# A change to a kernel

A Trainium2 kernel in raw Bass. Each change is traced through the code before it is run; then its result is given, and at the end why.

## The inputs

From the reference program:

~~~python
kernel_name = 'mk_adj_ffn_d2_adj_r2_97bfe7'
~~~

The reference program's inputs, by name, type and shape:

~~~text
x: float32 [32, 256, 128]
adj: float32 [256, 256]
L0_gnn_W1: float32 [256, 128]
L0_gnn_b1: float32 [256]
L0_gnn_g1: float32 [256]
L0_gnn_be1: float32 [256]
L0_gnn_W2: float32 [128, 256]
L0_gnn_b2: float32 [128]
L0_gnn_g2: float32 [128]
L0_gnn_be2: float32 [128]
L0_ffn_Wr: float32 [128, 8]
L0_ffn_br: float32 [8]
L0_ffn_ln_g: float32 [8, 128]
L0_ffn_ln_b: float32 [8, 128]
L0_ffn_W1: float32 [8, 128, 512]
L0_ffn_b1: float32 [8, 512]
L0_ffn_W2: float32 [8, 512, 128]
L0_ffn_b2: float32 [8, 128]
L1_gnn_Wg0: float32 [128, 128]
L1_gnn_bg0: float32 [128]
L1_gnn_Wg1: float32 [128, 128]
L1_gnn_bg1: float32 [128]
L1_gnn_Wih: float32 [4, 512, 128]
L1_gnn_Whh: float32 [4, 512, 128]
L1_gnn_bih: float32 [4, 512]
L1_gnn_bhh: float32 [4, 512]
L1_ffn_Wg: float32 [128, 8]
L1_ffn_bg: float32 [8]
L1_ffn_W1: float32 [8, 128, 512]
L1_ffn_b1: float32 [8, 512]
L1_ffn_W2: float32 [8, 512, 128]
L1_ffn_b2: float32 [8, 128]
~~~

## The kernel

This version passes the check below. Parts that the changes do not touch are left out, as marked.

~~~python
# ... lines 1 to 3 stand in the diff
F32 = mybir.dt.float32
F16 = mybir.dt.float16
BF16 = mybir.dt.bfloat16
I32 = mybir.dt.int32
ALU = mybir.AluOpType
ACT = mybir.ActivationFunctionType
AX = mybir.AxisListType
P = 128
B, T, D = 32, 256, 128
N = B * T
NT = N // P
E, H = 8, 512
HT = H // P
TOP_K = 2
EPS = 1e-5
# ... lines 19 to 30 left out
SC = 256.0
UNSC = 1.0 / (SC * SC)
HSC = 16.0
# ... lines 34 to 42 left out
class Chain:
    def __init__(self, eng, sem):
        self.eng, self.sem, self.base, self.k, self.i, self.per, self.each = eng, sem, 0, 0, None, 0, 0
    def now(self):
        return self.base + self.k if self.i is None else self.base + self.i * self.each + self.k
    def mark(self, ins):
        self.k += 1
        ins.then_inc(self.sem, 1)
    def wait(self):
        self.eng.wait_ge(self.sem, self.now())
    def link(self, ins):
        self.mark(ins)
        self.wait()
    def enter(self, i, per, step=1):
        assert per % step == 0
        self.base, self.k, self.i, self.per, self.each = self.base + self.k, 0, i, per, per // step
    def leave(self, count):
        assert self.k == self.per, (self.k, self.per)
        self.base, self.k, self.i = self.base + self.per * count, 0, None
def default_plan():
    return [("A",), ("P", 0, 0), ("W",), ("P", 0, 1), ("X", 0, 0), ("P", 0, 2), ("X", 0, 1), ("P", 0, 3), ("X", 0, 2),
            ("C", 0), ("P", 1, 0), ("X", 0, 3), ("C", 1), ("P", 1, 1), ("X", 1, 0), ("C", 2), ("P", 1, 2),
            ("X", 1, 1), ("C", 3), ("P", 1, 3), ("X", 1, 2), ("X", 1, 3)]
def graph_moe_kernel(nc, x, adj, L0_gnn_W1, L0_gnn_b1, L0_gnn_g1, L0_gnn_be1, L0_gnn_W2, L0_gnn_b2, L0_gnn_g2,
                     L0_gnn_be2, L0_ffn_Wr, L0_ffn_br, L0_ffn_ln_g, L0_ffn_ln_b, L0_ffn_W1, L0_ffn_b1, L0_ffn_W2,
                     L0_ffn_b2, L1_gnn_Wg0, L1_gnn_bg0, L1_gnn_Wg1, L1_gnn_bg1, L1_gnn_Wih, L1_gnn_Whh, L1_gnn_bih,
                     L1_gnn_bhh, L1_ffn_Wg, L1_ffn_bg, L1_ffn_W1, L1_ffn_b1, L1_ffn_W2, L1_ffn_b2, out, plan=None,
                     dump=False):
    plan = plan or default_plan()
    x_t = x.rearrange("b (h p) d -> p (b h) d", p=P)
    out_t = out.rearrange("b (h p) d -> p (b h) d", p=P)
    fW1 = (L0_ffn_W1, L1_ffn_W1)
    fW2 = (L0_ffn_W2, L1_ffn_W2)
    prep_order = [s[1:] for s in plan if s[0] == "P"]
    expert_order = [s[1:] for s in plan if s[0] == "X"]
    routed_with = {k + 1: s[1:] for k, s in enumerate(plan[:-1]) if s[0] == "P" and plan[k + 1][0] == "X"
                   and s[1:] != plan[k + 1][1:]}
    pool_order = []
    for s in plan:
        if s[0] == "P":
            pool_order.append(("scatter",) + s[1:])
        if s[0] == "X":
            pool_order.append(("gather",) + s[1:])
    with ExitStack() as ctx:
        def sb(name, shape, dt=F32):
            return ctx.enter_context(nc.sbuf_tensor(name, shape, dt))
        def sem(name):
            return ctx.enter_context(nc.semaphore(name))
# ... lines 91 to 94 left out
        xt = sb("x_tok", [P, NT, D])
        hid = sb("hid", [P, 2, N])
        o2T = hid[:, 0, :]
        taken = [0, 0]
        def carve(half, n):
            a = taken[half]
            taken[half] += n
            assert taken[half] <= N, taken
            return hid[:, half, a:a + n]
# ... lines 104 to 123 left out
        Wr = sb("Wr", [P, 2, E])
        Wrhl = sb("Wrhl", [P, 2, 2, E], F16)
# ... lines 126 to 190 left out
        hT, gate, cell, hcur, xl, zT, h1T, u2 = [], [], [], [], [], [], [], []
        for _ in range(2):
            hT.append(carve(0, QT * P).bitcast(F16).rearrange("p (s n) -> p s n", s=2))
            g4 = carve(0, 4 * 512)
            ch2 = carve(0, 2 * 512)
            gate.append(g4.rearrange("p (k n) -> p k n", k=4))
# ... lines 197 to 207 left out
        s_par = sem("s_par")
# ... lines 209 to 270 left out
        s_out = sem("s_out")
# ... lines 272 to 278 left out
        c_w0 = sem("c_w0")
        c_hp = sem("c_hp")
        c_h1 = sem("c_h1")
        c_u = sem("c_u")
        c_u2 = sem("c_u2")
        c_g = sem("c_g")
        c_hr = sem("c_hr")
        c_hh = sem("c_hh")
        c_hT = sem("c_hT")
        c_gp = [sem(f"c_gp{a}") for a in range(2)]
        c_ga = [sem(f"c_ga{a}") for a in range(2)]
        c_c = [sem(f"c_cell{a}") for a in range(2)]
        c_tc = [sem(f"c_tc{a}") for a in range(2)]
        c_h = [sem(f"c_hs{a}") for a in range(2)]
        c_bk = sem("c_bk")
        c_x3 = sem("c_x3")
        d_ch = sem("d_ch")
        a_ch = sem("a_ch")
        step = {k: sem(f"step_{k}") for k in ("pe", "act", "dve")}
        block = ctx.enter_context(nc.Block())
        def begin_step(eng, me, k):
            if k > 0 and False:
                for other in step:
                    if other != me:
                        eng.wait_ge(step[other], k)
        def end_step(eng, me):
            eng.drain().then_inc(step[me], 1)
        def lstm_half(k, low):
            return wihT[:, k, low, :] if k < SKIP else whhT[:, k - SKIP, low, :]
        def lstm_bank(k):
            return (6, 7, 0, 1, 2, 3)[k % 6]
        def by_parity(m, i, q):
            return 8 * i + (16 * (m * ((NBLK + 1 - q) // 2) + 1) - 8 * q)
        def half_of_weights(e, k, low):
            if k == 0:
                return (W1l if low else W1h)[:, bass.ds(e, 1), :, :].rearrange("p a t c -> p (a t) c")
            return W2hl[:, bass.ds(e, 1), :, low, :].rearrange("p a t c -> p (a t) c")
        def expert_registers(eng, who):
            return [eng.alloc_register(f"{who}_expert{q}") for q in range(2)]
        def load_expert_id(eng, regs, q, inst, i):
            eng.load(regs[q], ids[0:1, inst, bass.ds(i, 1)])
        def expert_id(eng, regs, q):
            return eng.snap(regs[q], min_val=0, max_val=E - 1)
        PAR_DMAS = 9
        ZFILLS = 2 * -(-SLOTS // (4 * P))
        W_IN = ("C", 1)
        @block.sync
        def _(sp):
            par = [0]
            for q in range(2):
                sp.sem_inc(s_yo[q], 16)
            def load(dst, src):
                par[0] += 1
                sp.dma_start(dst, src).then_inc(s_par, 16)
            sp.dma_start(adj_n, adj.rearrange("(t p) m -> p t m", p=P)).then_inc(s_adj, 16)
            sp.dma_start(xt[:, 0:GT, :], x_t[:, 0:GT, :]).then_inc(s_xin[0], 16)
            sp.dma_start(gw1, L0_gnn_W1.rearrange("(t p) d -> p t d", p=P)).then_inc(s_gw, 16)
            sp.dma_start(gw2, L0_gnn_W2).then_inc(s_gw, 16)
            sp.dma_start(bg0b[:, :], L1_gnn_bg0.partition_broadcast(P)).then_inc(s_gw, 16)
            nrows = 0
            for r, src in ((R_FB1[0], L0_ffn_b1.rearrange("e (t p) -> (e t) p", p=P)),
                           (R_FB1[1], L1_ffn_b1.rearrange("e (t p) -> (e t) p", p=P)),
# ... lines 341 to 348 left out
                           (R_BHH, L1_gnn_bhh.rearrange("s (t p) -> (s t) p", p=P))):
                sp.dma_start(rows[r:r + src.shape[0], :], src).then_inc(s_rows, 16)
                nrows += 1
            assert nrows == 12
            for k in range(1, G):
                sp.dma_start(xt[:, k * GT:(k + 1) * GT, :], x_t[:, k * GT:(k + 1) * GT, :]).then_inc(s_xin[k], 16)
            load(Wr[:, 0, :], L0_ffn_Wr)
            load(Wr[:, 1, :], L1_ffn_Wg)
            load(brb[:, 0, :], L0_ffn_br.partition_broadcast(P))
            load(brb[:, 1, :], L1_ffn_bg.partition_broadcast(P))
# ... lines 359 to 362 left out
            load(eb2[1][:, :, :], L1_ffn_b2.partition_broadcast(P))
            assert par[0] == PAR_DMAS
            def load_lstm(k):
                src = L1_gnn_Wih[k] if k < SKIP else L1_gnn_Whh[k - SKIP + 1]
                sp.dma_start(lstm_raw[k], src.rearrange("(t p) d -> p t d", p=P)).then_inc(s_lraw[k], 16)
            def load_expert(l, e, bufs):
                n = E * l + e
                for k in range(2):
                    if not (isinstance(e, int) and n == 0):
                        sp.wait_ge(s_wl, 2 * n - 1 + k)
                        if l == 0 and k == 0:
                            sp.wait_ge(s_fold, n)
                    src = fW1[l] if k == 0 else fW2[l].rearrange("e (t p) d -> e p t d", p=P)
                    if k == 0:
                        sp.dma_start(bufs[0], src[bass.ds(e, 1)].rearrange("a p h -> (a p) h")).then_inc(s_wst[0], 16)
                    else:
                        sp.dma_start(bufs[1].rearrange("p (t d) -> p t d", d=D),
                                     src[bass.ds(e, 1)].rearrange("a p t d -> (a p) t d")).then_inc(s_wst[1], 16)
            load_expert(0, 0, wstage)
            with sp.Fori(1, E) as e:
                load_expert(0, e, wstage)
            sp.wait_ge(s_bn2, 1)
            for k in range(NLSTM):
                load_lstm(k)
            def experts(m, inst):
                n_s = prep_order.index(inst)
                sp.wait_ge(s_sc[n_s % 2], 16 * GT * TOP_K * (n_s // 2 + 1))
                src = slots_in[n_s % 2].rearrange("(b p h) d -> b p h d", p=P, h=2)
                dst = slots_out[inst].rearrange("(b p h) d -> b p h d", p=P, h=2)
                def load_block(i, par):
                    sp.dma_start(xrow[par], src[bass.ds(i, 1)].rearrange("a p h d -> (a p) h d"))\
                      .then_inc(s_xr[par], 16)
                def store_block(i, par):
                    sp.wait_ge(s_y, i + (m * NBLK + 1))
                    sp.dma_start(dst[bass.ds(i, 1)].rearrange("a p h d -> (a p) h d"), yb_out[par])\
                      .then_inc(s_yo[par], 16)
                load_block(0, 0)
                load_block(1, 1)
                for i in range(4):
                    sp.wait_ge(s_T, m * NBLK + i + 1)
                    load_block(i + 2, i % 2)
                    if i == 3:
                        store_block(0, 0)
                with sp.Fori(4, NBLK - 3, 2) as i:
                    for q in range(2):
                        sp.wait_ge(s_T, i + (m * NBLK + q + 1))
                        load_block(i + (q + 2), q)
                        store_block(i + (q - 3), 1 - q)
                sp.wait_ge(s_T, m * NBLK + NBLK - 2)
                load_block(NBLK - 1, 0)
                for i in range(NBLK - 6, NBLK):
                    store_block(i, i % 2)
            done1 = 0
            m = 0
            for s in plan:
                if s == W_IN:
                    with sp.Fori(0, E) as e:
                        load_expert(1, e, wstage1)
                if s[0] == "X":
                    experts(m, s[1:])
                    m += 1
            for mm, (l, g) in enumerate(expert_order):
                for c in range(GT // 4 if l == 1 else 0):
                    sp.wait_ge(s_cb, mm * (GT // 4) + c + 1)
                    t = g * GT + 4 * c
                    sp.dma_start(out_t[:, t:t + 4, :], xt[:, t:t + 4, :]).then_inc(s_out, 16)
                    done1 += 1
            if dump:
                for k in step:
                    sp.wait_ge(step[k], len(plan))
                sp.dma_start(out_t, xt[:, :, :]).then_inc(s_out, 16)
                done1 += 1
            sp.wait_ge(s_out, 16 * done1)
            for q in range(2):
                sp.wait_ge(s_yo[q], 16 * m * ((NBLK + 1 - q) // 2) + 16)
        @block.gpsimd
        def _(pool):
            pool.memset(ident[:, :], 0.0).then_inc(s_cst, 1)
            pool.memset(tri[:, :], 1.0).then_inc(s_cst, 1)
            pool.memset(ones[:, :], 1.0).then_inc(s_cst, 1)
            pool.memset(one8[:, :], 1.0).then_inc(s_cst, 1)
            pool.memset(ej_mask[:, :], 1.0).then_inc(s_cst, 1)
            pool.iota(desc[:, :], [[-1, E]], base=E, channel_multiplier=0,
                      allow_small_or_imprecise_dtypes=True).then_inc(s_cst, 1)
            pool.iota(k_blk[:, :], [[BLK, KMAX]], base=0, channel_multiplier=0,
                      allow_small_or_imprecise_dtypes=True).then_inc(s_cst, 1)
            pool.iota(iota_b[:, :], [[1, NBLK]], base=0, channel_multiplier=0,
                      allow_small_or_imprecise_dtypes=True).then_inc(s_cst, 1)
            pool.memset(ident16[:, :], 0.0).then_inc(s_cst, 1)
            pool.memset(zero[:, :], 0.0).then_inc(s_zero, 1)
# ... lines 453 to 471 left out
            for what, l, g in pool_order:
# ... lines 473 to 483 left out
                else:
# ... lines 485 to 496 left out
                    for c in range(GT // 4 if m < len(expert_order) - 1 else 0):
                        pool.wait_ge(s_ga[c], 16 * 4 * TOP_K * (m + 1))
                        c4 = slice(4 * c, 4 * c + 4)
                        v = xt[:, g * GT + 4 * c:g * GT + 4 * c + 4, :]
# ... lines 501 to 509 left out
        def _(pe):
# ... lines 511 to 599 left out
            def prep(n, l, g):
# ... lines 601 to 615 left out
                for c in range(GT // 4):
                    pe.wait_ge(s_ltl, n * (GT // 4) + c + 1)
                    for t in range(4):
                        o = ps[:, 4, (4 * c + t) * 2 * E:(4 * c + t + 1) * 2 * E]
                        mm(o, lxT[c % 2][:, t * P:(t + 1) * P], Wrhl[:, l, :, :].rearrange("p k e -> p (k e)"),
                           start=True, stop=False)
                        last = mm(o[:, 0:E], lxT[c % 2][:, (4 + t) * P:(5 + t) * P], Wrhl[:, l, 0, :],
# ... lines 623 to 629 left out
            def experts(m, l, g, routed):
                inst = G * l + g
                lo = m * NBLK
                def transposes(i, q):
                    pe.wait_ge(s_xr[q], by_parity(m, i, q))
                    for half in range(2):
                        for h in range(2):
                            last = pe.transpose(xT[q][:, half * BLK + h * P:half * BLK + (h + 1) * P],
                                                xrow[q][:, h, half * D:(half + 1) * D], ident16[:, :])
# ... lines 639 to 669 left out
                if routed is not None:
# ... lines 671 to 690 left out
            def graph1(g):
# ... lines 692 to 719 left out
                            last = mm(ps[:, 4 * a + 2 + b // 2, (b % 2) * T:(b % 2 + 1) * T], u2[a][:, 2 * b + k, :],
                                      adjT[:, k, :], start=(k == 0), stop=(k == 1))
                        if b % 2:
                            last.then_inc(c_g, 1)
                NS = len(LSTM_STEPS)
                lo = g * GATES_PER_QUAD
                seen = [0, 0]
                for k, (p, s, half) in enumerate(LSTM_STEPS):
                    gates = (0, 2, 3) if s == 0 else (0, 2, 1, 3)
                    nw = T // p
                    nb = 2 if p == 1 else 4
                    w = nb * nw
                    for a in range(2):
                        hv = hT[a].rearrange("p s (b t) -> p s b t", b=4)
# ... lines 734 to 740 stand in the diff
                        for gt in gates:
                            o = ps[:, 4 * a + gt, 0:w]
                            wi = wihT[:, p - 1, :, gt * P:(gt + 1) * P]
                            mm(o, wi[:, 0, :], xin[:, 0], start=True, stop=False)
                            mm(o, wi[:, 0, :], xin[:, 1], start=False, stop=False)
                            mm_ = mm(o, wi[:, 1, :], xin[:, 0], start=False, stop=(s == 0))
                            if s > 0:
                                if gt == gates[0]:
                                    pe.wait_ge(c_h[a], g * NS + k)
                                wh = whhT[:, p - 2, :, gt * P:(gt + 1) * P]
                                mm(o, wh[:, 0, :], hcur[a][:, 0, 0:w], start=False, stop=False)
                                mm(o, wh[:, 0, :], hcur[a][:, 1, 0:w], start=False, stop=False)
                                mm_ = mm(o, wh[:, 1, :], hcur[a][:, 0, 0:w], start=False, stop=True)
                            mm_.then_inc(c_gp[a], 1)
                            seen[a] += 1
                for a in range(2):
                    pe.wait_ge(c_h[a], (g + 1) * NS)
                    pe.wait_ge(c_ga[a], lo + seen[a])
                    for h in range(2):
                        for t in range(4):
                            for k in range(2):
                                last = mm(ps[:, 4 * a + h, t * P:(t + 1) * P],
                                          hT[a][:, k, (4 * h + t) * P:(4 * h + t + 1) * P], ident16[:, :],
                                          start=(k == 0), stop=(k == 1))
                        last.then_inc(c_bk, 1)
            m = 0
            for k, s in enumerate(plan):
                begin_step(pe, "pe", k)
                if s[0] == "A":
                    setup()
                    graph0()
                elif s[0] == "W":
                    lstm_weights()
                elif s[0] == "P":
                    n = prep_order.index(s[1:])
                    prep(n, *s[1:])
                    if k + 1 not in routed_with:
                        count_selected(n)
                elif s[0] == "X":
                    experts(m, *s[1:], prep_order.index(routed_with[k]) if k in routed_with else None)
                    m += 1
                elif s[0] == "C":
                    graph1(s[1])
                end_step(pe, "pe")
        @block.scalar
        def _(act):
            regs = expert_registers(act, "act")
            ch = Chain(act, a_ch)
            roots = [0]
            def warm(func):
                act.activation(act_scratch[:, 1:2], act_scratch[:, 0:1], func)
            def root(dst, src, scale, bias):
                roots[0] += 1
                act.wait_ge(s_need, roots[0])
                act.activation(dst, src, ACT.Sqrt, bias=bias, scale=scale).then_inc(s_asq, 1)
            def ln_root(ntiles):
                root(stat[:, 4, 0:ntiles], stat[:, 3, 0:ntiles], 1.0, 0.0)
            def high_half(l, e, k, bufs):
                act.wait_ge(s_wst[k], 16 * (E * l + e + 1))
                dst = half_of_weights(e, k, 0)
                scale = lng_s[:, bass.ds(e, 1)] if l == 0 and k == 0 else SC
                act.activation(dst, bufs[k].rearrange("p (t c) -> p t c", t=HT), ACT.Copy, scale=scale)\
# ... lines 803 to 856 left out
            def lstm_weights():
                for k in range(NLSTM):
                    act.wait_ge(s_wT, k + 1)
                    act.activation(lstm_half(k, 0), bank(lstm_bank(k)), ACT.Copy, scale=SC).then_inc(s_wc, 1)
            def prep(n, l, g):
# ... lines 862 to 873 left out
                for t in range(GT):
                    if t % 4 >= 2:
                        last = act.activation(lnx[:, t, :], xt[:, g * GT + t, :], ACT.Identity,
# ... lines 877 to 883 left out
                for c in range(GT // 4):
# ... lines 885 to 887 left out
                    act.activation(lxT[c % 2][:, 0:4 * P], bank(c), ACT.Copy, scale=SC).then_inc(s_ltc, 1)
# ... lines 889 to 892 left out
                    else:
                        last = act.activation(lnh[n % 2][:, 4 * c:4 * c + 4, 0:D], lnx[:, 4 * c:4 * c + 4, :],
                                              ACT.Copy, scale=SC)
# ... lines 896 to 899 left out
            def experts(m, l, g, routed):
                inst = G * l + g
                lo = m * NBLK
                def gelu(i, q):
                    load_expert_id(act, regs, q, inst, i)
                    e = expert_id(act, regs, q)
                    for hp in range(2):
# ... lines 907 to 916 left out
                        ch.link(last)
                        act.activation(hh[q][:, 2 * hp:2 * hp + 2, :].rearrange("p t n -> p (t n)"),
                                       hf[:, hp * 2 * BLK:(hp + 1) * 2 * BLK], ACT.Copy, scale=SC).then_inc(s_gl, 1)
# ... lines 920 to 922 left out
                with act.Fori(2, NBLK - 1, 2) as i:
                    ch.enter(i - 2, 2, 2)
                    gelu(i, 0)
                    gelu(i + 1, 1)
                    ch.leave(NBLK // 2 - 1)
                gelu(NBLK - 1, 0)
                if routed is not None:
                    weight_exponentials(routed)
            def graph1(g):
# ... lines 932 to 937 left out
                for a in range(2):
                    act.wait_ge(c_rs, n + a + 1)
                    for t in range(1, QT, 2):
                        j = a * QT + t
                        last = act.activation(xl[a][:, t, :], xt[:, n * QT + j, :], ACT.Identity,
# ... lines 943 to 954 left out
                for a in range(2):
                    for h in range(2):
                        act.wait_ge(c_g, 2 * (n + a) + h + 1)
                        v = h1T[a][:, h * 512:(h + 1) * 512]
                        act.activation(v, bank(4 * a + 2 + h), ACT.Relu, scale=HSC).then_inc(c_hr, 1)
                        act.wait_ge(c_hr, 2 * (n + a) + h + 1)
                        act.activation(hT[a][:, 0, h * 512:(h + 1) * 512], v, ACT.Copy).then_inc(c_hh, 1)
# ... lines 962 to 964 left out
                for k, (p, s, half) in enumerate(LSTM_STEPS):
                    gates = (0, 2, 3) if s == 0 else (0, 2, 1, 3)
                    w = (T // p) * (2 if p == 1 else 4)
                    for a in range(2):
                        if k > 0:
                            act.wait_ge(c_h[a], g * NS + k)
                        for gt in gates:
                            seen[a] += 1
                            act.wait_ge(c_gp[a], lo + seen[a])
                            act.activation(gate[a][:, gt, 0:w], ps[:, 4 * a + gt, 0:w],
                                           ACT.Tanh if gt == 2 else ACT.Sigmoid, scale=1.0 / (SC * HSC),
                                           bias=bsum[:, (p - 1) * 4 + gt:(p - 1) * 4 + gt + 1]).then_inc(c_ga[a], 1)
                        act.wait_ge(c_c[a], g * NS + k + 1)
                        act.activation(gate[a][:, 2, 0:w], cell[a][:, 0:w], ACT.Tanh).then_inc(c_tc[a], 1)
                        e = k - 2
                        if ("C", g) == W_IN and 0 <= e < E:
                            high_half(1, e, a, wstage1)
            m = 0
            for k, s in enumerate(plan):
                begin_step(act, "act", k)
                if s[0] == "A":
                    setup_and_graph0()
                elif s[0] == "W":
                    lstm_weights()
                elif s[0] == "P":
                    n = prep_order.index(s[1:])
                    prep(n, *s[1:])
                    if k + 1 not in routed_with:
                        weight_exponentials(n)
                elif s[0] == "X":
                    experts(m, *s[1:], prep_order.index(routed_with[k]) if k in routed_with else None)
                    m += 1
                elif s[0] == "C":
                    graph1(s[1])
                end_step(act, "act")
        @block.vector
        def _(dve):
            regs = expert_registers(dve, "dve")
            ch = Chain(dve, d_ch)
            link, mark = ch.link, ch.mark
            tt, ts, stt = dve.tensor_tensor, dve.tensor_scalar, dve.scalar_tensor_tensor
            nroot = [0]
            def root():
                nroot[0] += 1
                dve.wait_ge(s_asq, nroot[0])
            def tile_stats(t0, nt):
                for t in range(nt):
                    last = dve.bn_stats(st[:, t, :], xt[:, bass.ds(t0 + t, 1), :].rearrange("p a d -> p (a d)"))
                link(last)
            def ln_variance(nt):
                s = lambda k: stat[:, k, 0:nt]
                mark(tt(s(0), st[:, 0:nt, 1], st[:, 0:nt, 4], ALU.add))
                mark(tt(s(1), st[:, 0:nt, 1], st[:, 0:nt, 4], ALU.subtract))
                link(tt(s(2), st[:, 0:nt, 2], st[:, 0:nt, 5], ALU.add))
                mark(ts(s(0), s(0), 0.5, None, ALU.mult))
                link(tt(s(1), s(1), s(1), ALU.mult))
                link(stt(s(3), s(1), D / 4.0, s(2), ALU.mult, ALU.add))
            def ln_stats(nt):
                s = lambda k: stat[:, k, 0:nt]
                ln_variance(nt)
                ts(s(3), s(3), 1.0 / D, EPS, ALU.mult, ALU.add).then_inc(s_need, 1)
                root()
                link(dve.reciprocal(s(5), s(4)))
            def layer_stats(k):
# ... lines 1029 to 1031 left out
                mark(dve.tensor_copy(stat_all[:, 0, k * GT:(k + 1) * GT], stat[:, 0, 0:GT]))
                link(dve.tensor_copy(stat_all[:, 1, k * GT:(k + 1) * GT], stat[:, 5, 0:GT]))
            def setup():
# ... lines 1035 to 1039 left out
                mark(dve.tensor_copy(adj_i, adj_n))
                link(dve.tensor_copy(adj_it, ps0))
                for t in range(2):
                    d = slice(t * P, (t + 1) * P)
                    mark(tt(adj_i[:, t, d], adj_i[:, t, d], ident[:, :], ALU.add))
                    mark(tt(adj_it[:, t, d], adj_it[:, t, d], ident[:, :], ALU.add))
                ch.wait()
                for t in range(2):
                    mark(tt(ahatT[:, 0, t * P:(t + 1) * P], adj_i[:, t, t * P:(t + 1) * P], ident[:, :], ALU.mult))
                mark(dve.reduce_sum(deg[:, 0, :], adj_i, axis=AX.X))
                mark(dve.reduce_sum(deg[:, 1, :], adj_it, axis=AX.X))
                ch.wait()
                link(dve.reduce_sum(deg[:, 2, :], ahatT[:, 0, :].rearrange("p (t m) -> p t m", t=2), axis=AX.X))
                link(tt(deg[:, 3, :], deg[:, 0, :], deg[:, 1, :], ALU.add))
                tt(deg[:, 3, :], deg[:, 3, :], deg[:, 2, :], ALU.subtract).then_inc(s_need, 1)
                root()
                link(dve.reciprocal(deg[:, 5, :], deg[:, 4, :]))
                mark(ts(adj_i[:, 0, :], adj_i[:, 0, :], deg[:, 5, 0:1], None, ALU.mult))
                ch.wait()
                ts(adj_i[:, 1, :], adj_i[:, 1, :], deg[:, 5, 1:2], None, ALU.mult).then_inc(s_ev, 1)
# ... lines 1060 to 1063 left out
                mark(ts(lng_s[:, :], vec[:, R_LNG:R_LNG + E], SC, None, ALU.mult))
                mark(tt(bsum[:, :], vec[:, R_BIH:R_BIH + 16], vec[:, R_BHH:R_BHH + 16], ALU.add))
                dve.wait_ge(s_tr, 3)
                mark(dve.tensor_copy(w1T, ps[:, 2, 0:GH]))
# ... lines 1068 to 1071 left out
                ch.wait()
                ts(ahatT[:, 0, :], ps[:, 4, 0:T], deg[:, 5, 0:1], None, ALU.mult)
                ts(ahatT[:, 1, :], ps[:, 4, T:2 * T], deg[:, 5, 1:2], None, ALU.mult).then_inc(s_ev, 1)
            def normalise_into(dst, j_of, nt):
                for t in range(nt):
                    last = ts(dst(t), j_of(t), stat[:, 0, t:t + 1], stat[:, 5, t:t + 1], ALU.subtract, ALU.mult)
                return last
            def graph0():
                def normalise(c, q):
                    if not (isinstance(c, int) and c < 2):
                        dve.wait_ge(s_agg, c - 1)
                    for t in range(4):
                        j = c * 4 + t
                        last = ts(xn[q][:, t, :], xt[:, bass.ds(j, 1), :].rearrange("p a d -> p (a d)"),
                                  stat_all[:, 0, bass.ds(j, 1)], stat_all[:, 1, bass.ds(j, 1)],
                                  ALU.subtract, ALU.mult)
                    last.then_inc(s_xn, 1)
                def stats1(c):
                    dve.wait_ge(s_h1c, 2 * c + 2)
                    for o in range(2):
                        last = dve.bn_stats(bnst[:, o, bass.ds(c, 1), :].rearrange("p a s -> p (a s)"),
                                            hid[:, o, bass.ds(c * 512, 512)])
                    mark(last)
                def pair(j):
                    for q in range(2):
                        normalise(2 * j + q + 2, q)
                        stats1(2 * j + q)
# ... lines 1099 to 1107 stand in the diff
                pair(1)
                layer_stats(3)
                with dve.Fori(2, NCH // 2 - 1) as j:
                    ch.enter(j - 2, 2)
                    pair(j)
                    ch.leave(NCH // 2 - 3)
                stats1(NCH - 2)
                stats1(NCH - 1)
                for k in range(2):
                    low_half(0, E - 1, k, wstage)
                expert_bias()
                ch.wait()
                for o in range(2):
                    mark(dve.bn_aggr(bnag[:, o, :], bnst[:, o, :, :].rearrange("p c s -> p (c s)")))
                ch.wait()
                ts(bnag[:, :, 1], bnag[:, :, 1], EPS, None, ALU.add).then_inc(s_need, 1)
                root()
                link(dve.reciprocal(bn1s[:, :], bnag[:, :, 1]))
# ... lines 1126 to 1131 stand in the diff
                        c = 2 * j + q
                        dve.wait_ge(s_o2, c + 1)
                        ts(o2T[:, bass.ds(c * 512, 512)], bank(6 + q), vec[:, R_B2:R_B2 + 1], None, ALU.add)\
                            .then_inc(s_o2c, 1)
                        dve.wait_ge(s_o2c, c + 1)
                        last = dve.bn_stats(bnst[:, 0, bass.ds(c, 1), :].rearrange("p a s -> p (a s)"),
                                            o2T[:, bass.ds(c * 512, 512)])
                        mark(last)
                    ch.leave(NCH // 2)
                ch.wait()
                link(dve.bn_aggr(bnag[:, 0, :], bnst[:, 0, :, :].rearrange("p c s -> p (c s)")))
                ts(bnag[:, 0, 1:2], bnag[:, 0, 1:2], EPS, None, ALU.add).then_inc(s_need, 1)
                root()
                link(dve.reciprocal(bn2s[:, :], bnag[:, 0, 1:2]))
                link(tt(bn2s[:, :], bn2s[:, :], vec[:, R_G2:R_G2 + 1], ALU.mult))
                link(tt(bn2t[:, :], bnag[:, 0, 0:1], bn2s[:, :], ALU.mult))
                tt(bn2t[:, :], vec[:, R_BE2:R_BE2 + 1], bn2t[:, :], ALU.subtract).then_inc(s_bn2, 1)
            def low_half(l, e, k, bufs):
                dve.wait_ge(s_wh, 2 * (E * l + e) + k + 1)
                scale = lng_s[:, bass.ds(e, 1)] if l == 0 and k == 0 else SC
                stt(half_of_weights(e, k, 1), bufs[k].rearrange("p (t c) -> p t c", t=HT), scale,
                    half_of_weights(e, k, 0), ALU.mult, ALU.subtract).then_inc(s_wl, 1)
            def expert_bias():
                dve.wait_ge(s_fold, E)
                mark(tt(eb1[:, 0, :], ps[:, 6, 0:E * HT], vec[:, R_FB1[0]:R_FB1[0] + E * HT], ALU.add))
                mark(dve.tensor_copy(eb1[:, 1, :], vec[:, R_FB1[1]:R_FB1[1] + E * HT]))
# ... lines 1158 to 1161 left out
            def lstm_weights():
                for k in range(NLSTM):
                    dve.wait_ge(s_wc, k + 1)
                    stt(lstm_half(k, 1), bank(lstm_bank(k)), SC, lstm_half(k, 0), ALU.mult, ALU.subtract)\
# ... lines 1166 to 1168 left out
            def prep(n, l, g):
                t0 = g * GT
                if l == 0:
                    for c in range(GT // 4):
                        dve.wait_ge(s_yt, g * (GT // 4) + c + 1)
                        v = xt[:, t0 + 4 * c:t0 + 4 * c + 4, :].rearrange("p t d -> p (t d)")
# ... lines 1175 to 1179 left out
                ts(z(6), z(3), 1.0 / D, EPS, ALU.mult, ALU.add).then_inc(s_need, 1)
                root()
                link(dve.reciprocal(z(5), z(4)))
                stt(z(1), z(0), -1.0, z(5), ALU.mult, ALU.mult).then_inc(s_rs, 1)
                if l == 0:
                    link(tt(z(7), z(5), z(5), ALU.mult))
                    link(tt(z(7), z(7), z(3), ALU.mult))
                    ts(z(7), z(7), 1.0 / D, EPS, ALU.mult, ALU.add).then_inc(s_need, 1)
                for t in range(GT):
                    if t % 4 < 2:
                        last = ts(lnx[:, t, :], xt[:, t0 + t, :], z(0)[:, t:t + 1], z(5)[:, t:t + 1],
                                  ALU.subtract, ALU.mult)
                    if t % 4 == 1:
                        last.then_inc(s_lx, 1)
                if l == 0:
                    root()
                    link(dve.reciprocal(z(7), z(7)))
                    ts(z(7), z(7), SC, None, ALU.mult).then_inc(s_xe, 1)
                    dve.wait_ge(s_xe, g + 1)
                for c in range(GT // 4):
                    dve.wait_ge(s_ltc, n * (GT // 4) + c + 1)
                    stt(lxT[c % 2][:, 4 * P:8 * P], bank(c), SC, lxT[c % 2][:, 0:4 * P], ALU.mult, ALU.subtract)\
# ... lines 1202 to 1204 left out
                    if l == 0:
                        for t in range(4 * c, 4 * c + 4):
                            mark(stt(v[:, t, D:2 * D], lnx[:, t, :], z(7)[:, t:t + 1], v[:, t, 0:D],
                                     ALU.mult, ALU.subtract))
                    else:
                        c4 = slice(4 * c, 4 * c + 4)
                        mark(stt(v[:, c4, D:2 * D], lnx[:, c4, :], SC, v[:, c4, 0:D], ALU.mult, ALU.subtract))
# ... lines 1212 to 1215 left out
                link(stt(L, sm, UNSC, mid(brb[:, l, :], GT), ALU.mult, ALU.add))
            def select():
                for k, oh in ((0, oh1), (1, oh2)):
# ... lines 1219 to 1223 left out
                    if k == 0:
                        link(stt(L, oh, -3.0e38, L, ALU.mult, ALU.add))
                tt(M16[:, :, :], oh1, oh2, ALU.add).then_inc(s_m, 1)
                tt(r(2), r(1), r(0), ALU.subtract).then_inc(s_exn, 1)
            def take_counts(n):
                dve.wait_ge(s_cnt, n + 1)
                mark(dve.tensor_copy(sm, ps[:, 5, 0:GT * E].rearrange("p (t e) -> p t e", e=E)))
                mark(dve.tensor_copy(ejt[:, :, :], ps[:, 5, 128:128 + GT * E].rearrange("p (t e) -> p e t", e=E)))
            def place_experts(inst):
                ch.wait()
                f = lambda z: z[:, :, :].rearrange("p e t -> p (e t)")
                link(dve.tensor_tensor_scan(f(ejc), ej_mask[:, :], f(ejt), 0.0, ALU.mult, ALU.add))
                mark(tt(ejt[:, :, :], ejc[:, :, :], ejt[:, :, :], ALU.subtract))
# ... lines 1237 to 1239 left out
                link(tt(r8[:, 2, :], r8[:, 1, :], r8[:, 0, :], ALU.subtract))
                mark(ts(r8[:, 2, :], r8[:, 2, :], float(BLK), None, ALU.mult))
                link(tt(geb[:, :, :], bc(iota_b[:, :], E - 1), mid(r8[0:1, 1, 0:E - 1], NBLK), ALU.is_ge))
                with nc.allow_low_precision(reason="counts are small integers"):
                    mark(dve.reduce_sum(ids[0:1, inst, 0:NBLK], geb[:, :, :], axis=AX.X))
            def place_tokens(inst):
                link(tt(sm, sm, ejt[:, :, :].rearrange("p e t -> p t e"), ALU.add))
                link(tt(sm, sm, mid(r8[:, 2, :], GT), ALU.add))
                for k, (oh, b) in enumerate(((oh1, ra), (oh2, rb))):
                    mark(tt(b, oh, sm, ALU.mult))
                ch.wait()
# ... lines 1251 to 1254 left out
            def weights(n, inst):
                dve.wait_ge(s_exd, n + 1)
                link(ts(r(4), r(2), 1.0, None, ALU.add))
# ... lines 1258 to 1265 left out
            def experts(m, l, g, routed):
                inst = G * l + g
                lo = m * NBLK
                if routed is not None:
# ... lines 1270 to 1273 left out
                def hidden_high(i, q):
                    dve.wait_ge(s_gl, 2 * i + (2 * lo + 1))
                    ts(hh[q][:, 0:2, :].rearrange("p t n -> p (t n)"), hf[:, 0:2 * BLK], SC, None, ALU.mult)\
                        .then_inc(s_hh, 1)
                def hidden_low(i, q, hp):
# ... lines 1279 to 1283 left out
                    stt(f(hl), hf[:, hp * 2 * BLK:(hp + 1) * 2 * BLK], SC, f(hh), ALU.mult, ALU.subtract)\
                        .then_inc(s_hl, 1)
                def result(i, q):
# ... lines 1287 to 1291 left out
                    stt(yb_out[q], sums[:, :, 0, :], UNSC, eb2[l][:, bass.ds(e, 1), :].to_broadcast([P, 2, D]),
                        ALU.mult, ALU.add).then_inc(s_yh, 1)
                    dve.wait_ge(s_yh, i + (lo + 1))
                    stt(yb_out[q], sums[:, :, 1, :], UNSC, yb_out[q], ALU.mult, ALU.add).then_inc(s_y, 1)
                take(0, 0)
                take(1, 1)
                if routed is not None:
# ... lines 1299 to 1305 left out
                if routed is not None:
# ... lines 1307 to 1310 left out
                for i in (2, 3):
# ... lines 1312 to 1316 left out
                    if routed is not None:
# ... lines 1318 to 1332 left out
                if routed is not None:
                    weights(n_r, inst_r)
                result(NBLK - 1, 0)
            def graph1(g):
# ... lines 1337 to 1341 left out
                for a in range(2):
                    r = slice(a * QT, (a + 1) * QT)
                    ts(stat[:, 3, r], stat[:, 3, r], 1.0 / D, EPS, ALU.mult, ALU.add).then_inc(c_need, 1)
                for a in range(2):
                    r = slice(a * QT, (a + 1) * QT)
                    dve.wait_ge(c_rt, n + a + 1)
                    link(dve.reciprocal(stat[:, 5, r], stat[:, 4, r]))
                    stt(stat[:, 1, r], stat[:, 0, r], -1.0, stat[:, 5, r], ALU.mult, ALU.mult).then_inc(c_rs, 1)
                    for t in range(0, QT, 2):
                        j = a * QT + t
                        last = ts(xl[a][:, t, :], xt[:, n * QT + j, :], stat[:, 0, j:j + 1], stat[:, 5, j:j + 1],
                                  ALU.subtract, ALU.mult)
                    last.then_inc(c_xl, 1)
                for a in range(2):
                    for h in range(2):
                        dve.wait_ge(c_w0, 2 * (n + a) + h + 1)
                        tt(h1T[a][:, h * 512:(h + 1) * 512].rearrange("p (b t) -> p b t", b=2),
                           bank(4 * a + 2 + h).rearrange("p (b t) -> p b t", b=2), mid(bmap[:, :], 2), ALU.add)\
                            .then_inc(c_hp, 1)
                for a in range(2):
                    for h in range(2):
# ... lines 1363 to 1368 stand in the diff
                        c = slice(h * 512, (h + 1) * 512)
                        tt(hT[a][:, 1, c], h1T[a][:, c], hT[a][:, 0, c], ALU.subtract).then_inc(c_hT, 1)
                lo = g * GATES_PER_QUAD
                seen = [0, 0]
                for k, (p, sstep, half) in enumerate(LSTM_STEPS):
                    nw = T // p
                    nb = 2 if p == 1 else 4
                    w = nb * nw
                    def new_cell(a):
                        cv = cell[a][:, 0:w]
                        i, f, c = (gate[a][:, z, 0:w] for z in range(3))
                        dve.wait_ge(c_ga[a], lo + seen[a] + 2)
                        if sstep == 0:
                            tt(cv, i, c, ALU.mult).then_inc(c_c[a], 1)
                        else:
                            mark(tt(i, i, c, ALU.mult))
                            dve.wait_ge(c_ga[a], lo + seen[a] + 3)
                            link(tt(cv, f, cv, ALU.mult))
# ... lines 1387 to 1408 stand in the diff
                    for h in range(2):
                        dve.wait_ge(c_bk, 2 * (n + a) + h + 1)
                        j = n * QT + a * QT + 4 * h
                        v = xt[:, j:j + 4, :].rearrange("p t d -> p (t d)")
                        stt(v, bank(4 * a + h), 1.0 / HSC, v, ALU.mult, ALU.add).then_inc(c_x3, 1)
                dve.wait_ge(c_x3, 2 * n + 4)
            def combine_last(m, l, g):
                for c in range(GT // 4):
                    dve.wait_ge(s_ga[c], 16 * 4 * TOP_K * (m + 1))
                    for k in range(TOP_K):
                        for t in range(4 * c, 4 * c + 4):
                            v = xt[:, g * GT + t, :]
                            last = stt(v, ygat[:, t, k, :], wts[:, G * l + g, k, t:t + 1], v, ALU.mult, ALU.add)
                        if k == 0:
                            link(last)
                    last.then_inc(s_cb, 1)
            m = 0
            for k, s in enumerate(plan):
                begin_step(dve, "dve", k)
                if s[0] == "A":
                    setup()
                    graph0()
                elif s[0] == "W":
                    lstm_weights()
                elif s[0] == "P":
                    n = prep_order.index(s[1:])
                    prep(n, *s[1:])
                    if k + 1 not in routed_with:
                        route_group(n, *s[1:])
                elif s[0] == "X":
                    experts(m, *s[1:], routed_with.get(k))
                    m += 1
                elif s[0] == "C":
                    graph1(s[1])
                end_step(dve, "dve")
            if expert_order:
                combine_last(m - 1, *expert_order[-1])
_INS = ["x", "adj", "L0_gnn_W1", "L0_gnn_b1", "L0_gnn_g1", "L0_gnn_be1", "L0_gnn_W2", "L0_gnn_b2", "L0_gnn_g2",
        "L0_gnn_be2", "L0_ffn_Wr", "L0_ffn_br", "L0_ffn_ln_g", "L0_ffn_ln_b", "L0_ffn_W1", "L0_ffn_b1", "L0_ffn_W2",
        "L0_ffn_b2", "L1_gnn_Wg0", "L1_gnn_bg0", "L1_gnn_Wg1", "L1_gnn_bg1", "L1_gnn_Wih", "L1_gnn_Whh",
        "L1_gnn_bih", "L1_gnn_bhh", "L1_ffn_Wg", "L1_ffn_bg", "L1_ffn_W1", "L1_ffn_b1", "L1_ffn_W2", "L1_ffn_b2"]
def kernel(**inputs):
    import numpy as _np
    import concourse.bacc as _bacc
    from concourse import mybir as _mybir
    from concourse.bass_utils import run_bass_kernel_spmd as _run
    nc = _bacc.Bacc("TRN2", target_bir_lowering=False, num_devices=1)
    arrays, args = {}, []
    for name in _INS:
        a = _np.ascontiguousarray(inputs[name])
        arrays[f"in_{name}"] = a
        args.append(nc.dram_tensor(f"in_{name}", a.shape, _mybir.dt.from_np(a.dtype), kind="ExternalInput").ap())
# ... lines 1461 to 1464 left out
~~~

## The check

Each version is built for the chip and then run in the instruction-level simulator with its race detector on. The run must end, and the outputs must be finite and agree with the reference within bounds. A version can fail by a data race, a semaphore race, a deadlock, NaN or inf, wrong values, a read of memory that it has not written, or a refusal by the build. The simulator fills memory that was never written with NaN and refuses most reads of bytes that still belong to an earlier tile.

## Change 1, to the kernel above

~~~diff
--- before.py
+++ after.py
@@ -1,3 +1,4 @@
+import functools
 from contextlib import ExitStack
 import concourse.bass as bass
 from concourse import mybir
@@ -734,7 +735,7 @@
                         xin = hv[:, :, nb * half:nb * half + nb, s:s + (nw - 1) * p + 1:p]
                         if k == 0:
                             pe.wait_ge(c_hT, 2 * (n + a) + 2)
-                        elif s == 0:
+                        elif s == 0 and p > 1:
                             pe.wait_ge(c_h[a], g * NS + k)
                         if k > 0:
                             pe.wait_ge(c_ga[a], lo + seen[a])
@@ -1099,9 +1100,6 @@
                         low_half(0, j, q, wstage)
                 normalise(0, 0)
                 normalise(1, 1)
-                dve.wait_ge(s_par, 16 * PAR_DMAS)
-                link(ts(Wrhl[:, :, 0, :], Wr[:, :, :], SC, None, ALU.mult))
-                mark(stt(Wrhl[:, :, 1, :], Wr[:, :, :], SC, Wrhl[:, :, 0, :], ALU.mult, ALU.subtract))
                 layer_stats(1)
                 pair(0)
                 layer_stats(2)
@@ -1126,6 +1124,9 @@
                 link(tt(bn1s[:, :], bn1s[:, :], vec[:, R_G1:R_G1 + 2], ALU.mult))
                 link(tt(bn1t[:, :], bnag[:, :, 0], bn1s[:, :], ALU.mult))
                 tt(bn1t[:, :], vec[:, R_BE1:R_BE1 + 2], bn1t[:, :], ALU.subtract).then_inc(s_bn1, 1)
+                dve.wait_ge(s_par, 16 * PAR_DMAS)
+                link(ts(Wrhl[:, :, 0, :], Wr[:, :, :], SC, None, ALU.mult))
+                mark(stt(Wrhl[:, :, 1, :], Wr[:, :, :], SC, Wrhl[:, :, 0, :], ALU.mult, ALU.subtract))
                 with dve.Fori(0, NCH // 2) as j:
                     ch.enter(j, 2)
                     for q in range(2):
@@ -1363,6 +1364,7 @@
                         dve.wait_ge(c_u, 2 * (n + a) + h + 1)
                         tt(u2[a][:, 4 * h:4 * h + 4, :], bank(4 * a + h).rearrange("p (t d) -> p t d", t=4),
                            mid(bg1b[:, :], 4), ALU.add).then_inc(c_u2, 1)
+                late_split = None
                 for a in range(2):
                     for h in range(2):
                         dve.wait_ge(c_hh, 2 * (n + a) + h + 1)
@@ -1387,22 +1389,31 @@
                             tt(cv, cv, i, ALU.add).then_inc(c_c[a], 1)
                         seen[a] += 3 if sstep == 0 else 4
                     def new_hidden(a):
-                        hv = hT[a].rearrange("p s (b t) -> p s b t", b=4)
                         dve.wait_ge(c_tc[a], g * NS + k + 1)
                         dve.wait_ge(c_ga[a], lo + seen[a])
+                        hs = gate[a][:, 3, 0:w]
+                        mark(tt(hs, hs, gate[a][:, 2, 0:w], ALU.mult))
+                    def split_hidden(a):
+                        ch.wait()
+                        hs = gate[a][:, 3, 0:w]
                         if sstep == p - 1:
-                            dst = hv[:, :, nb * half:nb * half + nb, sstep:sstep + (nw - 1) * p + 1:p]
-                            v = lambda z: z.rearrange("p (b t) -> p b t", b=nb)
+                            dst = hT[a].rearrange("p s (b t) -> p s b t", b=4)
+                            dst = dst[:, :, nb * half:nb * half + nb, sstep:sstep + (nw - 1) * p + 1:p]
+                            hs = hs.rearrange("p (b t) -> p b t", b=nb)
                         else:
                             dst = hcur[a][:, :, 0:w]
-                            v = lambda z: z
-                        hs = gate[a][:, 3, 0:w]
-                        link(tt(hs, hs, gate[a][:, 2, 0:w], ALU.mult))
-                        link(ts(dst[:, 0], v(hs), HSC, None, ALU.mult))
-                        stt(dst[:, 1], v(hs), HSC, dst[:, 0], ALU.mult, ALU.subtract).then_inc(c_h[a], 1)
+                        link(ts(dst[:, 0], hs, HSC, None, ALU.mult))
+                        stt(dst[:, 1], hs, HSC, dst[:, 0], ALU.mult, ALU.subtract).then_inc(c_h[a], 1)
                     for a in range(2):
                         new_cell(a)
+                        if late_split is not None:
+                            late_split()
+                            late_split = None
                         new_hidden(a)
+                        if p == 1 and (half, a) != (1, 1):
+                            late_split = functools.partial(split_hidden, a)
+                        else:
+                            split_hidden(a)
                         if ("C", g) == W_IN and 0 <= k - 2 < E:
                             low_half(1, k - 2, a, wstage1)
                 for a in range(2):
~~~

### Trace

1. The hunks, in diff order.
 - `import functools`: Python only.
 - PE `graph1`: the `wait_ge(c_h[a], g*NS+k)` ahead of an s == 0 step is now kept only for p > 1. It guards reads of `hT[a]` and touches banks 4a+gate.
 - DVE `graph0`: the wait on `s_par` and the two writes of `Wrhl` leave the place before `layer_stats(1)`.
 - DVE `graph0`: the same three lines land after the `s_bn1` increment, before `Fori(0, NCH // 2)`.
 - DVE `graph1`: `late_split = None` is added.
 - DVE `graph1`: `new_hidden` keeps only the product into `gate[a][:, 3]`. `split_hidden` takes the two writes of `hT`/`hcur` and the `c_h[a]` increment. For p == 1, except (half, a) == (1, 1), it is held as `functools.partial(split_hidden, a)` and run after the next `new_cell`.

2. The `Wrhl` move: who reads it first? The printed reader is PE `prep`, `mm(o, lxT..., Wrhl[:, l, :, :]...)`, after `pe.wait_ge(s_ltl, ...)`. `s_ltl` follows DVE work in `prep`, which comes after graph0 in the plan. The source `Wr` is a buffer of its own made by `sb`, not a carve of `hid`, so graph0 does not overwrite it. `s_par` reaches 16*9 = 144 from loads that SP issues before the expert loads, so the wait can be met.

3. Does the low half of `Wrhl` complete before PE reads it? Its `mark` raises `d_ch`. The graph0 loop ends in `ch.leave(NCH // 2)` and `ch.wait()`, whose value includes that mark. The `s_ltl` increments come after this wait in DVE program order, so both halves are complete by then.

4. Chain arithmetic at the new place. `link` and `mark` add 2 to `k` before `ch.enter(j, 2)`, which folds `self.base + self.k` into the base. Inside the loop two marks are made per trip (q = 0, 1), matching per = 2. At the old place the same 2 were added before `layer_stats(1)`, and `ch.enter(j - 2, 2)` folds whatever was there. The counts hold.

5. Chain use in `graph1`. `new_hidden(a)` marks the product. `split_hidden(a)` opens with `ch.wait()`, so the product has completed before `ts(dst[:, 0], hs, ...)` reads it. The `link` on that `ts` covers the read of `dst[:, 0]` by the `stt`. For p > 1 the split follows at once, and the chain is the old one.

6. Deadlock question at p == 1. `LSTM_STEPS` itself is not printed, but `half` takes values 0 and 1 at p == 1: w = 256*2 = 512 and nb = 2 of the four `b` positions per half, and the code tests `(half, a) != (1, 1)`. The deferral runs as follows.
 - Half 0: new_cell(0), new_hidden(0), hold(0); new_cell(1), run held(0), new_hidden(1), hold(1).
 - Half 1: new_cell(0), run held(1), new_hidden(0), hold(0); new_cell(1), run held(0), new_hidden(1), split(1).
 ACT at half 1, a = 0 waits `c_h[0]`, given by held(0), which depends on the a = 1 gates of half 0; ACT issues these after tanh of a = 0. ACT at half 1, a = 1 waits `c_h[1]` from held(1), which DVE reaches after new_cell(0) of half 1. That needs only the a = 0 gates, which ACT has already been able to run. PE no longer waits `c_h` here, only `c_ga`. No cycle appears.

7. Does the held product survive? `gate[1][:, 3]` is rewritten by ACT in the next step only after `act.wait_ge(c_h[1], g * NS + k)`. The increment for that comes from the held split's own `stt`. The source bytes are protected.

8. Is the removed PE wait sound if the splits go where intended? At half 1, `xin = hv[:, :, 2:4, ...]` reads columns 512 to 1023 of both planes. An intended half 0 split writes `dst[:, :, 0:2, ...]`, columns 0 to 511. These are disjoint, and the PSUM gate banks are released by `c_ga[a]`. So the removed wait needs the held split to keep `half` = 0.

9. Does it keep that value? `functools.partial(split_hidden, a)` binds only `a`. The body reads `half`, `nb`, `nw`, `w`, `p` and `sstep` from the enclosing `graph1`, where they are assigned anew in each trip of `for k, (p, sstep, half) in enumerate(LSTM_STEPS)`. Python looks up such free variables at call time.
 - held(0) of half 0 runs in the same trip: half = 0, columns 0 to 511 of `hT[0]`, as meant.
 - held(1) of half 0 runs in the next trip, after `new_cell(0)`. With the halves consecutive, `half` is now 1. The slice is `dst[:, :, nb * half:nb * half + nb, ...]` = 2:4, columns 512 to 1023 of `hT[1]`. The other values agree: p = 1, w = 512, sstep = 0.
 - held(0) of half 1 runs in the same trip, as meant.
 - A last step (p > 1) reads its values at once, in its own trip.
 If the halves were not adjacent, the held slice would take still other loop values, so that would not help.

10. What orders that stray write against PE? PE at half 1, a = 1 reads `hT[1]` columns 512 to 1023 in `mm(o, wi[:, 0, :], xin[:, 0], ...)`, `xin[:, 1]` and again `xin[:, 0]`, for gates 0, 2 and 3. Taking g = 0 and p == 1 first (k = 0, 1), its only wait is `c_ga[1] >= 3`. The stray DVE `ts` comes after `c_tc[1] >= 1`, `c_ga[1] >= 3` and then `c_ga[0] >= 5` (lo + seen + 2 with seen = 3). `c_ga[0]` at 5 shows that PE finished two a = 0 gates of step 1. It says nothing of the a = 1 matmuls, which PE issues later. In the other direction, PE no longer has `c_h[1] >= 1` before its reads, because that wait was dropped for p == 1. Neither side waits for the other: an unordered write and read of the same SBUF bytes.

11. Consequence for values. Columns 0 to 511 of `hT[1]` keep the p = 1 input instead of its output, and the p = 2 steps then use them. Columns 512 to 1023 may feed half 1 with half 0's hidden state. The results would be finite and wrong, but this shows only when outputs are compared after the run. The race is met in the first `graph1`, ("C", 0).

12. Weighing. The `Wrhl` move, the chain counts and the progress of the waits close. The held closure misplaces a write in every `graph1`, and the same change removed the wait that would have ordered PE's read against it. The race holds on every schedule because no semaphore path joins the two accesses, and it precedes the comparison of wrong values. The forecast is a data race on `hT[1]`, between the DVE split and PE's half 1 matmuls, with wrong values behind it.

Verdict before the run: it fails with a data race (chance of passing: 3 in 100).

### Result

The version failed with a data race.

~~~text
RaceCondition: Single-core race (core 0)
WRITE(hid) without proper synchronization with prior op READ(hid) which is PE instruction #2763, but this WRITE is only synchronized with PE instructions through #2751.
Prior Instruction I-5979 :  PE Matmult out=[dt.float32@ps_set+3584:[[4096, 128], [1, 512]]] in=[dt.float16@hid_set+8704:[[32768, 128], [1, 512]], dt.float16@wihT_set+896:[[4096, 128], [1, 128]]] start_tensor_calc=False stop_tensor_calc=True tile_size=(128, 128) tile_position=(0, 0)  update:S[c_gp1]++1
Current Instruction I-18332 : DVE TensorScalarPtr wait:S[d_ch]>=346 out=[dt.float16@hid_set+8704:[[32768, 128], [1, 512]]] in=[dt.float32@hid_set+6656:[[16384, 128], [1, 512]], 16] op0=AluOpType.mult reverse0=False op1=AluOpType.bypass reverse1=False apply_transpose=False is_tensor_scalar_addr=False is_scalar_tensor_tensor=False is_tensor_tensor_scan=False negate_second_output=False  update:S[d_ch]++1
~~~

## Trying a fix

Step 9 found this fault. The DVE write at fp16 `hid_set+8704` is `hT[1]` column 512, its source 6656 is `gate[1][:, 3]`; PE reads there for gate 3 (`ps_set+3584`), twelve matmuls past #2751. A repair can freeze `half` per trip; the `def` does so for every call.

~~~diff
--- before.py
+++ after.py
@@ -1394,5 +1394,5 @@
                         hs = gate[a][:, 3, 0:w]
                         mark(tt(hs, hs, gate[a][:, 2, 0:w], ALU.mult))
-                    def split_hidden(a):
+                    def split_hidden(a, half=half):
                         ch.wait()
                         hs = gate[a][:, 3, 0:w]
~~~

Each trip's function now keeps its own `half`, so the split held over from half 0 writes columns 0 to 511 of `hT[1]`, while PE reads 512 to 1023 without the dropped wait. The other late-read names agree across the two p == 1 trips, likely adjacent since `LSTM_STEPS` is not printed. No count or buffer changes. The remaining risk is a second fault hidden behind the race, such as in the moved `Wrhl` lines, whose chain counts close. Chance of passing: 93 in 100.

The patched version passed the check.

The run confirms that freezing `half` cures the race and yields values that agree; the patched version was not run on a chip. It adds no wait, and it keeps the deferred split and the dropped PE wait. The `Wrhl` move passed with the rest. That the two p == 1 steps are adjacent is inferred, as `LSTM_STEPS` is not printed. No second place with the same slip is printed.

## Why change 1 failed

The rule, shown by the message, is that a write needs a semaphore path from an earlier read of the same bytes by another engine. Before the change each split ran in its own trip, with its own `half`, and PE also waited for `c_h[a]`. By the code a chip is harmed too, since half 0's output for a = 1 never reaches columns 0 to 511. Restoring the PE wait alone would likely leave ordered but wrong values (not run).

The trace in hindsight. The forecast was right. Step 9 decided it by asking when `half` is read, and step 10 by asking what orders the write against PE's a = 1 matmuls. Step 8 holds: it made the dropped wait depend on the held split keeping `half` = 0, and the patched version passed with the wait still dropped. Steps 2 and 3 rest partly on left-out lines: the `s_ltl` increment and the allocation of buffers near `Wr` are not fully printed. Steps 6 and 9 took the two p = 1 halves as likely adjacent in the unprinted `LSTM_STEPS`; the gap of 12 matmuls fits. The wrong values of step 11 were not reached by the failing run.

To carry over. When a change defers a nested Python function to a later loop trip, check every free variable it reads, not just the bound argument, and recompute the slice it writes at call time before accepting a wait that was removed because the slices looked disjoint.
